# A change to a kernel

A Trainium2 kernel in Tile for eight cores. Each change is traced through the code before it is run; then its result is given, and at the end why.

## The reference

~~~python
import numpy as np
import jax
import jax.numpy as jnp
def _softmax(x, axis=-1):
    return jax.nn.softmax(x, axis=axis)
def _gelu(x):
    return jax.nn.gelu(x, approximate=True)
def _silu(x):
    return jax.nn.silu(x)
def _sigmoid(x):
    return jax.nn.sigmoid(x)
def _layernorm(x, axis=-1, eps=1e-05):
    m = jnp.mean(x, axis=axis, keepdims=True)
    v = jnp.var(x, axis=axis, keepdims=True)
    return (x - m) / jnp.sqrt(v + eps)
def _scatter_add(tgt, idx, src, axis=0):
    return tgt.at[idx].add(src)
def _segment_sum(src, seg, n):
    return jax.ops.segment_sum(src, seg, n)
kernel_name = 'mk_seq_preln_d1_jaxref_r8_a2981b'
def setup_float32(seed: int=0):
    np.random.seed(seed)
    _w = jnp.asarray
    def _L0_attn_setup():
        import jax, jax.numpy as jnp
        import numpy as np
        D_K, D_MODEL, NUM_HEADS = (64, 128, 16)
        def _xavier(key, shape):
            fan_in, fan_out = (shape[-2], shape[-1])
            limit = float(np.sqrt(6.0 / (fan_in + fan_out)))
            return jax.random.uniform(key, shape, jnp.float32, -limit, limit)
        key = jax.random.key(0)
        kx, kq, kk, kv, ko = jax.random.split(key, 5)
        x = jax.random.normal(kx, (2, 256, D_MODEL), dtype=jnp.float32)
        w_q = _xavier(kq, (NUM_HEADS, D_MODEL, D_K))
        w_k = _xavier(kk, (NUM_HEADS, D_MODEL, D_K))
        w_v = _xavier(kv, (NUM_HEADS, D_MODEL, D_K))
        w_o = _xavier(ko, (NUM_HEADS * D_K, D_MODEL))
        return {'x': x, 'w_q': w_q, 'w_k': w_k, 'w_v': w_v, 'w_o': w_o}
    _L0_attn_in = _L0_attn_setup()
    def _L0_ffn_setup():
        import math
        import jax, jax.numpy as jnp
        import numpy as np
        B, S, D, F, E = (8, 256, 128, 512, 8)
        CAPACITY_FACTOR = 1.0
        key = jax.random.key(0)
        k1, k2, k3, k4 = jax.random.split(key, 4)
        x = jax.random.normal(k1, (B, S, D), dtype=jnp.float32)
        Wr = jax.random.normal(k2, (D, E), dtype=jnp.float32) * (1.0 / math.sqrt(D))
        W1 = jax.random.normal(k3, (E, D, F), dtype=jnp.float32) * (1.0 / math.sqrt(D))
        W2 = jax.random.normal(k4, (E, F, D), dtype=jnp.float32) * (1.0 / math.sqrt(F))
        return {'x': x, 'Wr': Wr, 'W1': W1, 'W2': W2}
    _L0_ffn_in = _L0_ffn_setup()
    _d = {'L0_attn_x': _L0_attn_in['x'], 'L0_attn_w_q': _L0_attn_in['w_q'], 'L0_attn_w_k': _L0_attn_in['w_k'], 'L0_attn_w_v': _L0_attn_in['w_v'], 'L0_attn_w_o': _L0_attn_in['w_o'], 'L0_ffn_Wr': _L0_ffn_in['Wr'], 'L0_ffn_W1': _L0_ffn_in['W1'], 'L0_ffn_W2': _L0_ffn_in['W2']}
    _x0 = _d['L0_attn_x']
    _d['L0_attn_x'] = jax.random.normal(jax.random.fold_in(jax.random.key(0), 1), (4, 1024, 128), dtype=_x0.dtype)
    del _x0
    return _d
def reference_float32(L0_attn_x, L0_attn_w_q, L0_attn_w_k, L0_attn_w_v, L0_attn_w_o, L0_ffn_Wr, L0_ffn_W1, L0_ffn_W2):
    def _L0_attn_ref(x, w_q, w_k, w_v, w_o):
        import jax, jax.numpy as jnp
        import numpy as np
        D_K, D_MODEL, NUM_HEADS = (64, 128, 16)
        def _xavier(key, shape):
            fan_in, fan_out = (shape[-2], shape[-1])
            limit = float(np.sqrt(6.0 / (fan_in + fan_out)))
            return jax.random.uniform(key, shape, jnp.float32, -limit, limit)
        scale = 1.0 / jnp.sqrt(jnp.asarray(D_K, dtype=jnp.float32))
        q = jnp.einsum('bsd,hdk->bhsk', x, w_q)
        k = jnp.einsum('bsd,hdk->bhsk', x, w_k)
        v = jnp.einsum('bsd,hdk->bhsk', x, w_v)
        scores = jnp.einsum('bhqk,bhmk->bhqm', q, k) * scale
        weights = jax.nn.softmax(scores, axis=-1)
        z = jnp.einsum('bhqm,bhmk->bhqk', weights, v)
        b, h, s, dk = z.shape
        z = jnp.transpose(z, (0, 2, 1, 3)).reshape(b, s, h * dk)
        z = jnp.einsum('bse,ed->bsd', z, w_o)
        return x + z
    def _L0_ffn_ref(x, Wr, W1, W2):
        import math
        import jax, jax.numpy as jnp
        import numpy as np
        B, S, D, F, E = (8, 256, 128, 512, 8)
        CAPACITY_FACTOR = 1.0
        b, s, d = x.shape
        t = b * s
        cap = max(math.ceil(t * CAPACITY_FACTOR / E), 1)
        xf = x.reshape(t, d)
        probs = jax.nn.softmax(xf.astype(jnp.float32) @ Wr, axis=-1)
        eidx = jnp.argmax(probs, axis=-1)
        p_tok = jnp.take_along_axis(probs, eidx[:, None], axis=1)[:, 0]
        onehot = jax.nn.one_hot(eidx, E, dtype=jnp.int32)
        rank_all = jnp.cumsum(onehot, axis=0) - onehot
        rank = jnp.take_along_axis(rank_all, eidx[:, None], axis=1)[:, 0]
        keep = rank < cap
        slot = jnp.where(keep, rank, cap)
        dispatch = jnp.zeros((E, cap + 1), dtype=jnp.int32).at[eidx, slot].set(jnp.arange(t, dtype=jnp.int32))
        valid = jnp.zeros((E, cap + 1), dtype=bool).at[eidx, slot].set(keep)
        dispatch = dispatch[:, :cap]
        valid = valid[:, :cap]
        xe = xf[dispatch]
        h = jnp.maximum(jnp.einsum('ecd,edf->ecf', xe, W1), 0.0)
        ye = jnp.einsum('ecf,efd->ecd', h, W2)
        pe = p_tok[dispatch]
        ye = ye * (pe * valid.astype(ye.dtype))[:, :, None]
        y = jnp.zeros((t, d), dtype=x.dtype).at[dispatch.reshape(-1)].add(ye.reshape(E * cap, d).astype(x.dtype))
        return y.reshape(b, s, d)
    x = L0_attn_x
    x = x + _L0_attn_ref(_layernorm(x, axis=-1), L0_attn_w_q, L0_attn_w_k, L0_attn_w_v, L0_attn_w_o)
    x = x + _L0_ffn_ref(_layernorm(x, axis=-1), L0_ffn_Wr, L0_ffn_W1, L0_ffn_W2)
    return x
_drawn_inputs = setup_float32
def setup_float32(seed=0):
    import zlib
    import numpy as np
    out = dict(_drawn_inputs(seed))
    spreads = {}
    factors = {}
    for name, (base, spread) in spreads.items():
        noise = np.random.default_rng([zlib.crc32(name.encode()), seed]).standard_normal(out[name].shape)
        drawn = base * np.exp(spread * noise) if base else spread * noise
        out[name] = jnp.asarray(drawn.astype(out[name].dtype))
    for name, factor in factors.items():
        out[name] = (out[name] * factor).astype(out[name].dtype)
    return out
def setup_inputs():
    return {k: jnp.asarray(v).astype(jnp.bfloat16) for k, v in setup_float32(0).items()}
def reference(**inputs):
    out = reference_float32(**{k: v.astype(jnp.float32) for k, v in inputs.items()})
    return jax.tree.map(lambda v: v.astype(jnp.bfloat16), out)
~~~

## The kernel

This version passes the check below. Parts that the changes do not touch are left out, as marked.

~~~python
import contextlib
import ml_dtypes
import numpy as np
import concourse.bass as bass
import concourse.tile as tile
from concourse import mybir
from concourse.libnrt import (
    PhysicalAddress,
    get_dma_mask_from_physical,
    logical_to_physical_core_id,
)
F32 = mybir.dt.float32
BF16 = mybir.dt.bfloat16
U32 = mybir.dt.uint32
ACTF = mybir.ActivationFunctionType
ALU = mybir.AluOpType
AX = mybir.AxisListType
POOL = mybir.EngineType.Pool
CHIP = [list(range(8))]
E_N = 8
S_BUFS, M_BUFS = 5, 3
CAP = 512.0
EPS = 1e-5
BIG = 1e25
def input_shard_spec():
    return {"L0_attn_x": (("core_a", "core_b"), None, None)}
def route(arm, target_rank):
    rank = arm.logical % 8
    lg = arm.logical - rank + target_rank
    pd = logical_to_physical_core_id(lg, arm.node_id_4, trn_type="TRN2")
    pa = PhysicalAddress.from_phys(pd)
    mask = get_dma_mask_from_physical(arm.pa.phys, pd)
    return pa, mask
class Clocks:
    def __init__(self, m, s):
        self.pe = self.dve = self.act = 0
        self.m, self.s = [0] * m, [0] * s
        self.mi = self.si = self.none = 0
        self.exps_left = 64
        self.use_s = False
    def slot_free(self, kind):
        m = self.m[self.mi % len(self.m)]
        if kind == "any" and self.exps_left == 0:
            return min(m, self.s[self.si % len(self.s)])
        return m
    def do_task(self, start, cost, kind):
        self.pe = start + cost
        self.use_s = (
            kind == "any" and self.exps_left == 0
            and self.s[self.si % len(self.s)] < self.m[self.mi % len(self.m)]
        )
    def pick(self):
        if self.exps_left == 0 and self.act + 480 < self.dve + 598:
            return "act"
        return "dve"
    def hold(self):
        if self.use_s:
            ref = (self.s, self.si % len(self.s))
            self.si += 1
        else:
            ref = (self.m, self.mi % len(self.m))
            self.mi += 1
        ref[0][ref[1]] = 1e9
        return ref
    def release(self, ref, eng, cost):
        t = max(getattr(self, eng), self.pe + 200) + cost
        setattr(self, eng, t)
        ref[0][ref[1]] = t + 150
        return t + 150
    def evac(self, eng, cost):
        if eng == "none":
            t = self.pe + 200 + cost
            ref = self.hold()
            ref[0][ref[1]] = t
            return t
        return self.release(self.hold(), eng, cost)
    def qk_start(self, ready):
        n = len(self.s)
        f = [self.s[(self.si + i) % n] for i in range(4)]
        return max(self.pe, ready, f[0], f[1], max(f[2], f[3]) - 380)
# ... lines 81 to 95 left out
def popcount(x):
    return bin(x).count("1")
def kernel(tc, ins, outs):
# ... lines 99 to 104 left out
    with (
        tc.sbuf_pool(name="const", bufs=1) as cp,
        tc.sbuf_pool(name="work", bufs=2) as wp,
        tc.sbuf_pool(name="exact", bufs=1) as fp,
        tc.psum_pool(name="psS", bufs=S_BUFS) as psS,
        tc.psum_pool(name="psM", bufs=M_BUFS) as psM,
    ):
        xt = cp.tile([128, 8, 128], BF16, name="xt")
        for hf, eng in ((0, nc.sync), (1, nc.scalar)):
            eng.dma_start(
                out=xt[:, 4 * hf:4 * hf + 4, :],
                in_=x_in[0, 512 * hf:512 * hf + 512, :].rearrange("(p j) d -> p j d", j=4),
# ... lines 117 to 120 left out
        wk = cp.tile([128, 8, 64], BF16, name="wk")
        wq = cp.tile([128, 8, 64], BF16, name="wq")
        wv = cp.tile([128, 8, 64], BF16, name="wv")
        for t, src in ((wk, wk_in), (wq, wq_in), (wv, wv_in)):
            nc.sync.dma_start(out=t[:], in_=src[bass.ds(spar * 8, 8), :, :].rearrange("h d k -> d h k"))
        wo = cp.tile([128, 4, 128], BF16, name="wo")
# ... lines 127 to 131 left out
        prevb = cp.tile([40, 129], BF16, name="prevb")
        nc.sync.dma_start(out=prevb[:], in_=tri[bass.ds(spid, 1), :, :].rearrange("o r m -> (o r) m"))
        wr = cp.tile([128, 8], BF16, name="wr")
        nc.sync.dma_start(out=wr[:], in_=wr_in[:, :])
        w1 = cp.tile([128, E_N, 512], BF16, name="w1")
        w2 = cp.tile([128, E_N, 4, 128], BF16, name="w2")
# ... lines 138 to 142 left out
        wka = cp.tile([128, 16, 64], BF16, name="wka")
        wqa = cp.tile([128, 16, 64], BF16, name="wqa")
        wva = cp.tile([128, 16, 64], BF16, name="wva")
        for t, src in ((wka, wk_in), (wqa, wq_in), (wva, wv_in)):
            nc.sync.dma_start(out=t[:], in_=src[:, :, :].rearrange("h d k -> d h k"))
        woa = cp.tile([128, 8, 128], BF16, name="woa")
        nc.sync.dma_start(out=woa[:], in_=wo_in[:, :].rearrange("(g p) d -> p g d", p=128))
        ppar = nc.gpsimd.partition_id() % 2
        ident = cp.tile([128, 128], BF16, name="ident")
        nc.gpsimd.memset(ident[:], 1.0)
        nc.gpsimd.affine_select(
            out=ident[:], in_=ident[:], compare_op=ALU.is_equal, fill=0.0, base=0,
            pattern=[[-1, 128]], channel_multiplier=1,
        )
        vaug = [cp.tile([128, 8, 2, 65], BF16, name=f"vaug{i}") for i in range(4)]
        for v in vaug:
            nc.gpsimd.memset(v[:, :, :, 64:65], 1.0)
        lst = cp.tile([128, 128], BF16, name="lst")
        nc.gpsimd.memset(lst[:], 1.0)
        nc.gpsimd.affine_select(
            out=lst[:], in_=lst[:], compare_op=ALU.is_gt, fill=0.0, base=0,
            pattern=[[1, 128]], channel_multiplier=-1,
        )
        iota8 = cp.tile([128, 8], U32, name="iota8")
        nc.gpsimd.iota(iota8[:], pattern=[[1, 8]], base=0, channel_multiplier=0, allow_small_or_imprecise_dtypes=True)
        epst = cp.tile([128, 1], F32, name="epst")
        nc.vector.memset(epst[:], EPS)
        sel = cp.tile([128, 5, 128], BF16, name="sel")
        nc.vector.memset(sel[:], 0.0)
        for j in range(5):
            nc.vector.memset(sel[:, j, j:j + 1], 1.0)
        sim = Clocks(M_BUFS, S_BUFS)
        psend = cp.tile([128, 4, 128], BF16, name="psend")
        precv = cp.tile([128, 4, 128], BF16, name="precv")
        cnt_send = cp.tile([5, 8], BF16, name="cnt_send")
        cnt_recv = cp.tile([40, 8], BF16, name="cnt_recv")
        osend = cp.tile([128, 4, 128], BF16, name="osend")
        orecvA = cp.tile([128, 8, 3, 128], BF16, name="orecvA")
        orecvB = cp.tile([128, 8, 1, 128], BF16, name="orecvB")
        cnt_send2 = cp.tile([5, 8], BF16, name="cnt_send2")
        cnt_recv2 = cp.tile([40, 8], BF16, name="cnt_recv2")
        osend2 = cp.tile([128, 4, 128], BF16, name="osend2")
        orecv2 = cp.tile([128, 8, 4, 128], BF16, name="orecv2")
        okn = cp.tile([1, 1], F32, name="okn")
        flag = cp.tile([1, 1], mybir.dt.int32, name="flag")
        nc.gpsimd.memset(orecvA[:], 0.0)
        nc.gpsimd.memset(orecvB[:], 0.0)
        def mslot(shape, dt, name):
            if sim.use_s:
                t = psS.tile([128, 4, 128], F32, name="S", tag="S")
                return t[:] if len(shape) == 3 and shape[1] == 4 else t[:, :shape[1], :]
            return psM.tile(shape, dt, name=name, tag="M")[:]
        xn = cp.tile([128, 8, 128], BF16, name="xn")
        xnTt = cp.tile([128, 2, 512], BF16, name="xnT")
        xnT = [xnTt[:, i, :] for i in range(2)]
        xnTo = cp.tile([128, 512], BF16, name="xnTo")
        bown = cp.tile([128, 4, 128], F32, name="bown")
        base = [cp.tile([128, 2, 128], F32, name=f"base{j}") for j in range(4)]
        lnt = []
        for hf in range(2):
            lnt.append([
                cp.tile(shp, F32, name=f"ln{hf}{i}") for i, shp in enumerate(([128, 4, 6], [128, 4, 2], [128, 4], [128, 4], [128, 4]))
            ])
        def ln1_stats(hf, js):
            st = lnt[hf][0]
            for j in js:
                nc.vector.bn_stats(st[:, j, :], xt[:, 4 * hf + j, :])
        def ln1_rstd(hf):
            st, mv, lnv, rstd, nb = lnt[hf]
            for j in range(4):
                nc.vector.bn_aggr(mv[:, j, :], st[:, j, :])
            nc.scalar.activation(lnv[:], mv[:, :, 1], ACTF.Ln, bias=epst[:])
            nc.scalar.activation(rstd[:], lnv[:], ACTF.Exp, scale=-0.5)
        def ln1_norm(hf, js):
            st, mv, lnv, rstd, nb = lnt[hf]
            if js[0] == 0:
                nc.vector.scalar_tensor_tensor(nb[:], mv[:, :, 0], -1.0, rstd[:], op0=ALU.mult, op1=ALU.mult)
                nc.scalar.activation(
                    xn[:, 4 * hf + 3, :], xt[:, 4 * hf + 3, :], ACTF.Identity, bias=nb[:, 3:4], scale=rstd[:, 3:4]
                )
            for j in js:
                b = 4 * hf + j
                nc.vector.tensor_scalar(
                    xn[:, b, :], xt[:, b, :], mv[:, j, 0:1], rstd[:, j:j + 1], op0=ALU.subtract, op1=ALU.mult
                )
        def ln1_tp(hf):
            tp = mslot([128, 4, 128], BF16, "tp")
            for j in range(4):
                nc.tensor.transpose(tp[:, j, :], xn[:, 4 * hf + j, :], ident[:])
            nc.vector.tensor_copy(xnT[hf].rearrange("d (j p) -> d j p", j=4), tp)
        def ln1_base():
          for j in range(4):
            for hf in range(2):
                nc.gpsimd.tensor_tensor(base[j][:, hf], xt[:, 4 * hf + j], xn[:, 4 * hf + j], op=ALU.add)
        woc = cp.tile([128, 4, 128], BF16, name="woc")
        wom = cp.tile([128, 4], F32, name="wom")
        last = {}
        def after(inst, name):
            tc.add_manual_dep(
                inst.ins, name,
                mybir.DependencyInfo(mybir.DependencyClass.NoSync, mybir.DependencyReason.SCHED_ONLY),
            )
        def centre_wo():
            i = nc.vector.tensor_reduce(wom[:], wo[:], axis=AX.X, op=ALU.add)
            after(i, last["part0"])
            nc.vector.tensor_scalar(wom[:], wom[:], 1.0 / 128, None, op0=ALU.mult)
            for g in range(4):
                i = nc.gpsimd.tensor_scalar(woc[:, g, :], wo[:, g, :], wom[:, g:g + 1], None, op0=ALU.subtract)
                after(i, last["pair0"])
        warm = cp.tile([128, 256], BF16, name="warm")
        nc.vector.memset(warm[:], 0.0)
        KT = [[cp.tile([128, 512], BF16, name=f"KT{i}_{c}") for c in range(2)] for i in range(4)]
        QT = [cp.tile([128, 2, 512], BF16, name=f"QT{i}") for i in range(4)]
        QL = [cp.tile([128, 2, 128], BF16, name=f"QL{i}") for i in range(4)]
        def hpw(w, hp):
            return w[:, 2 * hp:2 * hp + 2, :].rearrange("d h k -> d (h k)")
        def evac(eng, dst, src):
            if eng == "act":
                nc.scalar.copy(dst, src)
            else:
                nc.vector.tensor_copy(dst, src)
        def proj_kq(w, hp, dst, hf, eng="dve"):
            ps = mslot([128, 512], F32, "pj")
            nc.tensor.matmul(ps, lhsT=hpw(w, hp), rhs=xnT[hf], start=True, stop=True)
            evac(eng, dst, ps)
        def proj_v(hp, hf, eng="dve"):
            ps = mslot([128, 4, 128], F32, "pv")
            for j in range(4):
                nc.tensor.matmul(
                    ps[:, j, :], lhsT=xnT[hf][:, 128 * j:128 * j + 128], rhs=hpw(wv, hp), start=True, stop=True
                )
            evac(eng, vaug[hp][:, 4 * hf:4 * hf + 4, :, 0:64], ps.rearrange("p j (h k) -> p j h k", h=2))
        def last_q(hp):
            nc.gpsimd.tensor_copy(QL[hp][:, 0, :], QT[hp][:, bass.ds(ppar, 1), 384:512].rearrange("p o c -> p (o c)"))
            nc.gpsimd.tensor_copy(QL[hp][:, 1, :], QT[hp][:, bass.ds(1 - ppar, 1), 384:512].rearrange("p o c -> p (o c)"))
        rdy = {}
        def proj_task(hp, parts):
            for kind, hf in parts:
                yield 0, 264
                if kind == "k":
                    proj_kq(wk, hp, KT[hp][hf][:], hf)
                elif kind == "q":
                    proj_kq(wq, hp, QT[hp][:, hf, :], hf)
                else:
                    proj_v(hp, hf)
                rdy[kind, hp, hf] = sim.evac("dve", 598)
                if kind == "q" and ("q", hp, 1 - hf) in rdy:
                    last_q(hp)
        zb = [cp.tile([128, 512], BF16, name=f"zb{i}") for i in range(8)]
        rcs = cp.tile([128, 8, 8], F32, name="rcs")
        def qcols(hp, qb):
            if qb % 4 == 3:
                return QL[hp][:, qb // 4, :]
            return QT[hp][:, qb // 4, 128 * (qb % 4):128 * (qb % 4) + 128]
        def qk(hp, qb, kh):
            q = qcols(hp, qb)
            p = wp.tile([128, 2, 4, 128], BF16, name="P", tag="P", bufs=12)
            s = [psS.tile([128, 4, 128], F32, name="S", tag="S") for _ in range(2)]
            for k in range(4):
                for i in range(2):
                    nc.tensor.matmul(
                        s[i][:, k, :], lhsT=KT[hp][kh][64 * i:64 * i + 64, 128 * k:128 * k + 128],
                        rhs=q[64 * i:64 * i + 64, :], start=True, stop=True,
                    )
            for i in range(2):
                nc.scalar.activation(p[:, i], s[i][:], ACTF.Exp, scale=0.125)
            return p
        def pv_mms(o, hp, kh, p):
            for i in range(2):
                for k in range(4):
                    nc.tensor.matmul(
                        o[:, i, :], lhsT=p[:, i, k, :], rhs=vaug[hp][:, 4 * kh + k, i, :],
                        start=(kh == 0 and i == 0 and k == 0), stop=(kh == 1 and k == 3), skip_group_check=True,
                    )
        def pv_norm(o, hp, qb):
            rc = rcs[:, qb, 2 * hp:2 * hp + 2]
            nc.vector.reciprocal(rc, o[:, :, 64])
            nc.vector.tensor_tensor(
                zb[qb][:, 128 * hp:128 * hp + 128].rearrange("p (i k) -> p i k", i=2),
                o[:, :, 0:64], rc[:, :, None].to_broadcast([128, 2, 64]), op=ALU.mult,
            )
        oks = cp.tile([128, 8], F32, name="oks")
        okb = cp.tile([128, 8], BF16, name="okb")
        nc.gpsimd.memset(oks[:], 1.0)
        def in_range(dst, qb, also):
            sums = rcs[:, qb, :]
            t = wp.tile([128, 8], F32, name="rng")
            u = wp.tile([128, 8], F32, name="rng2")
            nc.gpsimd.tensor_scalar(t[:], sums, BIG, None, op0=ALU.is_le)
            nc.gpsimd.tensor_scalar(u[:], sums, 1.0 / BIG, None, op0=ALU.is_ge)
            nc.gpsimd.tensor_tensor(t[:], t[:], also, op=ALU.mult)
            nc.gpsimd.tensor_tensor(dst, t[:], u[:], op=ALU.mult)
        part = [cp.tile([128, 2, 128], F32, name=f"part{j}") for j in range(3)]
        OH = cp.tile([128, 4, 8], BF16, name="OH")
        hres = cp.tile([128, 4, 128], F32, name="hres")
        hpre = cp.tile([128, 4, 128], F32, name="hpre")
        ysb = [cp.tile([128, 128], F32, name=f"ysb{j}") for j in range(4)]
        zrdy = {}
        zT3 = cp.tile([128, 4, 128], BF16, name="zT3")
        hT3 = cp.tile([128, 128], BF16, name="hT3")
        hc = cp.tile([128, 2, 128], BF16, name="hc")
        def pre_last():
            st = wp.tile([128, 6], F32, name="st2")
            mv = wp.tile([128, 2], F32, name="mv2")
            hcf = cp.tile([128, 128], F32, name="hcf")
            nc.vector.bn_stats(st[:], hpre[:, 3, :])
            nc.vector.bn_aggr(mv[:], st[:])
            nc.gpsimd.tensor_scalar(hcf[:], hpre[:, 3, :], mv[:, 0:1], None, op0=ALU.subtract)
            nc.gpsimd.tensor_copy(hc[:, 0, :], hcf[:])
            nc.gpsimd.tensor_tensor(hc[:, 1, :], hcf[:], hc[:, 0, :], op=ALU.subtract)
        def z_last(hps):
            yield max(zrdy[3]), 66 * len(hps)
            tp = mslot([128, 4, 128], BF16, "ztp")
            for g in hps:
                nc.tensor.transpose(tp[:, g, :], zb[3][:, 128 * g:128 * g + 128], ident[:])
            nc.vector.tensor_copy(zT3[:, hps[0]:hps[-1] + 1, :], tp[:, hps[0]:hps[-1] + 1, :])
            r = sim.evac("dve", 68 + 66 * len(hps))
            if hps[-1] < 3:
                yield r, 330
                aT = mslot([128, 128], F32, "attnT")
                for i in range(2):
                    nc.tensor.matmul(aT, lhsT=hc[:, i, :], rhs=ident[:], start=(i == 0), stop=False, skip_group_check=True)
                last["ref"] = sim.hold()
            else:
                yield r, 66
                aT = last["aT"]
            for g in hps:
                nc.tensor.matmul(
                    aT, lhsT=woc[:, g, :], rhs=zT3[:, g, :], start=False, stop=(g == 3), skip_group_check=True
                )
            if hps[-1] < 3:
# ... lines 374 to 377 left out
        def attn_last():
            yield 0, 264
            a = mslot([128, 128], F32, "attn")
            for g in range(4):
                nc.tensor.matmul(a, lhsT=zT3[:, g, :], rhs=wo[:, g, :], start=(g == 0), stop=(g == 3))
            nc.vector.tensor_tensor(hres[:, 3, :], a, hpre[:, 3, :], op=ALU.add)
            sim.evac("dve", 202)
            last["prob"](ln_rstd(wp, hres[:, 3, :])[1])
        def z_attn(qb, then=None):
            yield max(zrdy[qb]), 264
            tp = mslot([128, 4, 128], BF16, "ztp")
            for g in range(4):
                nc.tensor.transpose(tp[:, g, :], zb[qb][:, 128 * g:128 * g + 128], ident[:])
            zT = wp.tile([128, 4, 128], BF16, name="zT")
            nc.vector.tensor_copy(zT[:], tp)
            r = sim.evac("dve", 331)
            yield r, 264
            a = mslot([128, 128], F32, "attn")
            for g in range(4):
                nc.tensor.matmul(a, lhsT=zT[:, g, :], rhs=wo[:, g, :], start=(g == 0), stop=(g == 3))
# ... lines 398 to 401 left out
            else:
                nc.vector.tensor_copy(psend[:, 3, :], a)
            r = sim.evac("dve", 200)
            if then is not None:
                then(r)
        def exact():
            pa = psM.tile([128, 4, 128], F32, name="fa", tag="M")[:]
            pb = psM.tile([128, 4, 128], F32, name="fb", tag="M")[:]
            ps = (pa, pb)
            nc.gpsimd.memset(orecv2[:], 0.0)
            fl = lambda ap: ap.rearrange("p a b -> p (a b)")
            h2 = fp.tile([128, 128], BF16, name="fh2")
            ysbx = fp.tile([128, 4, 128], F32, name="fy")
            qT = fp.tile([64, 4, 128], BF16, name="fqT")
            kT = fp.tile([64, 2, 512], BF16, name="fkT")
            vt = fp.tile([128, 8, 64], BF16, name="fv")
            pr = fp.tile([128, 2, 512], BF16, name="fpr")
            pT = fp.tile([128, 8, 128], BF16, name="fpT")
            zt = fp.tile([128, 64, 64], BF16, name="fz")
            m2 = fp.tile([128, 2], F32, name="fm2")
            nm = fp.tile([128, 1], F32, name="fnm")
            s2 = fp.tile([128, 2], F32, name="fs2")
            rs = fp.tile([128, 1], F32, name="frs")
            at = lambda t, i: t[:, bass.ds(i, 1), :].rearrange("p o d -> p (o d)")
            def transposes(src):
                for k in range(8):
                    nc.tensor.matmul(ps[k // 4][:, k % 4, :], lhsT=src(k), rhs=ident[:], start=True, stop=True)
                for hf in range(2):
                    nc.vector.tensor_copy(pT[:, 4 * hf:4 * hf + 4, :], ps[hf])
            with tc.For_i(0, 16) as h:
                nc.tensor.matmul(fl(pa)[0:64], lhsT=at(wqa, h), rhs=xnTo[:], start=True, stop=True)
                nc.vector.tensor_copy(fl(qT[:]), fl(pa)[0:64])
                for hf in range(2):
                    nc.tensor.matmul(fl(pb)[0:64], lhsT=at(wka, h), rhs=xnT[hf], start=True, stop=True)
                    nc.vector.tensor_copy(kT[:, hf, :], fl(pb)[0:64])
                for k in range(8):
                    nc.tensor.matmul(
                        fl(pa)[:, 64 * k:64 * k + 64], lhsT=xnT[k // 4][:, 128 * (k % 4):128 * (k % 4) + 128],
                        rhs=at(wva, h), start=True, stop=True,
                    )
                nc.vector.tensor_copy(fl(vt[:]), fl(pa))
                with tc.For_i(0, 4) as j:
                    for hf in range(2):
                        nc.tensor.matmul(fl(ps[hf]), lhsT=at(qT, j), rhs=kT[:, hf, :], start=True, stop=True)
                        nc.vector.tensor_reduce(m2[:, hf:hf + 1], fl(ps[hf]), axis=AX.X, op=ALU.max)
                    nc.vector.tensor_scalar(nm[:], m2[:, 0:1], m2[:, 1:2], -0.125, op0=ALU.max, op1=ALU.mult)
                    for hf in range(2):
                        nc.scalar.activation(
                            pr[:, hf, :], fl(ps[hf]), ACTF.Exp, bias=nm[:], scale=0.125, accum_out=s2[:, hf:hf + 1]
                        )
                    transposes(lambda k: pr[:, k // 4, 128 * (k % 4):128 * (k % 4) + 128])
# ... lines 453 to 457 left out
                    nc.vector.reciprocal(rs[:], rs[:])
                    nc.vector.tensor_scalar(at(zt, j * 16 + h), pa[:, 0, 0:64], rs[:], None, op0=ALU.mult)
            h2Tf = fp.tile([128, 128], BF16, name="fh2T")
            ohf = fp.tile([128, 8], F32, name="fohf")
            hsf = fp.tile([128, 4, 128], BF16, name="fhs")
            with tc.For_i(0, 4) as j:
# ... lines 464 to 467 left out
                mean, rstd = ln_rstd(fp, at(hres, j))
                nc.vector.tensor_scalar(h2[:], at(hres, j), mean, rstd, op0=ALU.subtract, op1=ALU.mult)
                nc.tensor.matmul(pb[:, 0, :], lhsT=h2[:], rhs=ident[:], start=True, stop=True)
                nc.vector.tensor_copy(h2Tf[:], pb[:, 0, :])
                nc.tensor.matmul(pa[:, 0, 0:8], lhsT=h2Tf[:], rhs=wr[:], start=True, stop=True)
                lgs = fp.tile([128, 8], F32, name="lgs")
                nc.vector.tensor_copy(lgs[:], pa[:, 0, 0:8])
# ... lines 475 to 478 left out
                with tc.For_i(0, E_N) as e:
                    for t in range(4):
                        nc.tensor.matmul(
                            pa[:, t, :], lhsT=w1v[:, bass.ds(e, 1), t, :].rearrange("d o p -> d (o p)"),
                            rhs=h2Tf[:], start=True, stop=True,
                        )
                    nc.scalar.activation(hsf[:], pa, ACTF.Relu)
                    for t in range(4):
                        nc.tensor.matmul(
# ... lines 488 to 490 left out
                    nc.vector.scalar_tensor_tensor(
                        acc, pb[:, 0, :], ohf[:, bass.ds(e, 1)], acc, op0=ALU.mult, op1=ALU.add
                    )
            own = fp.tile([5, 8], BF16, name="fown")
            counts(pb[:, 0, 0:8], own)
            nc.gpsimd.tensor_tensor(cnt_send2[:], own[:], orecv2[0:5, 0, 0, 0:8], op=ALU.add)
            exchange_counts(cnt_recv2, cnt_send2, s_cnt2)
            rk = pa[:, 0, 0:32].rearrange("p (j e) -> p j e", j=4)
            ranks_own(rk)
            ranks_prev(rk, cnt_recv2)
            kp = fp.tile([128, 4, 8], F32, name="fkp")
# ... lines 502 to 508 left out
        def fallback():
            n = mslot([128, 8], F32, "nok")
            nc.tensor.matmul(n[0:1, :], lhsT=prevb[:, 128:129], rhs=cnt_recv[:], start=True, stop=True)
            nc.vector.tensor_reduce(okn[:], n[0:1, :], axis=AX.X, op=ALU.min)
            nc.vector.tensor_scalar(flag[:], okn[:], 1023.5, None, op0=ALU.is_lt)
            val = nc.values_load(
                flag[0:1, 0:1], min_val=0, max_val=1,
                skip_runtime_bounds_check_because="the flag is the result of a comparison",
            )
            with tc.If(val != 0, preferred_fallthrough_block=True):
                exact()
        def ln_rstd(pool, h):
            st = pool.tile([128, 6], F32, name="st2")
            mv = pool.tile([128, 2], F32, name="mv2")
            nc.vector.bn_stats(st[:], h)
            nc.vector.bn_aggr(mv[:], st[:])
            lnv = pool.tile([128, 1], F32, name="lnv2")
            rstd = pool.tile([128, 1], F32, name="rstd2")
            nc.scalar.activation(lnv[:], mv[:, 1:2], ACTF.Ln, bias=epst[:])
            nc.scalar.activation(rstd[:], lnv[:], ACTF.Exp, scale=-0.5)
            return mv[:, 0:1], rstd[:]
        def onehot(pool, j, lg, ohf):
            mx = pool.tile([128, 8], F32, name="mx")
            nc.vector.max(mx[:], lg)
            mi = pool.tile([128, 8], U32, name="mi")
            nc.vector.max_index(mi[:], mx[:], lg)
            blk = OH[:, j:j + 1, :] if isinstance(j, int) else OH[:, bass.ds(j, 1), :]
            blk = blk.rearrange("p o e -> p (o e)")
            nc.vector.tensor_tensor(blk, iota8[:], mi[:, 0:1].to_broadcast([128, 8]), op=ALU.is_equal)
            eng = nc.vector if pool is fp else nc.gpsimd
            eng.tensor_copy(ohf, blk)
            return mx[:, 0:1]
        def weight(pool, j, lg, mx, ohf, scale=None):
            nmx = pool.tile([128, 1], F32, name="nmx")
            nc.vector.tensor_scalar(nmx[:], mx, -1.0 if scale is None else scale, None if scale is None else -1.0,
                                    op0=ALU.mult, **({} if scale is None else {"op1": ALU.mult}))
            ex = pool.tile([128, 8], F32, name="ex")
            se = pool.tile([128, 1], F32, name="se")
# ... lines 547 to 549 left out
            pb = pool.tile([128, 1], F32, name="prob")
# ... lines 551 to 557 left out
        def moe(j, hready):
            nc.vector.tensor_tensor(hres[:, j, :], hpre[:, j, :], precv[:, j, :], op=ALU.add)
            mean, rstd = ln_rstd(wp, hres[:, j, :])
            h2 = wp.tile([128, 128], BF16, name="h2")
# ... lines 562 to 566 left out
            h2T = wp.tile([128, 128], BF16, name="h2T", bufs=3)
# ... lines 568 to 572 left out
            lgs = wp.tile([128, 8], F32, name="lgs")
            nc.vector.tensor_copy(lgs[:], lg)
            sim.evac("dve", 75)
            ohf = wp.tile([128, 8], F32, name="ohf", bufs=3)
# ... lines 577 to 584 left out
        def moe_last(r):
# ... lines 586 to 588 left out
            ohf = wp.tile([128, 8], F32, name="ohf", bufs=3)
            mx = onehot(wp, 3, lg, ohf[:])
            lgs = wp.tile([128, 8], F32, name="lgs")
# ... lines 592 to 601 left out
        def window():
            return sim.exps_left == 0 and "oh3" not in rdy
        yps = {}
        def experts_masked(j, hT, oh_ready):
            hm = wp.tile([128, 8, 128], BF16, name="hm")
# ... lines 607 to 620 left out
            for o in ["u0", "u1", "u2", "d0", "u3", "d1", "u4", "d2", "u5", "d3", "u6", "d4", "u7", "d5", "d6", "d7"]:
                e = int(o[1])
                if o[0] == "u":
# ... lines 624 to 627 left out
                    hs[e] = wp.tile([128, 4, 128], BF16, name="hs", tag="hs", bufs=18)
# ... lines 629 to 648 left out
        def combine(j):
            src = yps[j][0] if j in yps else ysb[j][:]
            nc.vector.scalar_tensor_tensor(
                osend[:, j, :], src, cf[:, j:j + 1], hres[:, j, :], op0=ALU.mult, op1=ALU.add
            )
            if j in yps:
                sim.release(yps[j][1], "dve", 263)
            else:
                sim.dve += 263
        def experts(j, h2T, hT_ready, ohf):
            hs, hsr = {}, {}
            def up(e):
                ps = mslot([128, 4, 128], F32, "hT")
                for t in range(4):
                    nc.tensor.matmul(ps[:, t, :], lhsT=w1v[:, e, t, :], rhs=h2T[:], start=True, stop=True)
                hs[e] = wp.tile([128, 4, 128], BF16, name="hs", tag="hs", bufs=18)
                eng = "act" if window() else sim.pick()
                if eng == "act":
                    nc.scalar.activation(hs[e][:], ps, ACTF.Relu)
                else:
                    nc.vector.tensor_scalar(hs[e][:], ps, 0.0, None, op0=ALU.max)
                hsr[e] = sim.evac(eng, 598 if eng == "dve" else 480)
            def select(y, e):
                acc = ysb[j][:]
                for i in range(2):
                    if e + i == 0:
                        nc.vector.tensor_scalar(acc, y[:, 0, :], ohf[:, 0:1], None, op0=ALU.mult)
                    else:
                        nc.vector.scalar_tensor_tensor(
                            acc, y[:, i, :], ohf[:, e + i:e + i + 1], acc, op0=ALU.mult, op1=ALU.add
                        )
            held = []
            def down(e):
# ... lines 682 to 684 left out
                elif hold:
                    full = mslot([128, 4, 128], F32, "y")
                    y = full[:, 0:2, :]
                    held.append(full[:, 2:4, :])
                    sim.evac("none", 4000)
                else:
                    y = mslot([128, 2, 128], F32, "y")
                for i in range(2):
                    for t in range(4):
# ... lines 694 to 699 left out
                else:
                    select(y, e)
                    sim.evac("dve", 526)
            order = ["u0", "u1", "u2", "d0", "u3", "u4", "d2", "u5", "u6", "d4", "u7", "d6"]
            for o in order:
# ... lines 705 to 712 left out
        cf = cp.tile([128, 4], F32, name="cf")
        OHp = cp.tile([128, 4, 8], F32, name="OHp")
        bc = lambda ap, n: ap[:, None, :].to_broadcast([ap.shape[0], n, 8])
        def counts(cps, dst):
            for j in range(4):
                nc.tensor.matmul(cps, lhsT=sel[:, j, :], rhs=OH[:, j, :], start=(j == 0), stop=False)
            nc.tensor.matmul(cps, lhsT=sel[:, 4, :], rhs=okb[:], start=False, stop=True)
            nc.vector.tensor_copy(dst[:], cps[0:5, :])
        def ranks_own(rk):
            for j in range(4):
                nc.tensor.matmul(
                    rk, lhsT=lst[:], rhs=bc(OH[:, j, :], 4), start=(j == 0), stop=False, skip_group_check=True
                )
                if j < 3:
                    nc.tensor.matmul(
                        rk[:, j + 1:4, :], lhsT=ident[:], rhs=bc(OH[:, j, :], 3 - j),
                        start=False, stop=False, skip_group_check=True,
                    )
        def ranks_prev(rk, recv):
            nc.tensor.matmul(
                rk, lhsT=prevb[:, 0:128], rhs=bc(recv[:], 4), start=False, stop=True, skip_group_check=True
            )
        def ranks():
            yield rdy["oh"], 30
            cps = mslot([128, 8], F32, "cps")
            counts(cps, cnt_send)
            r = sim.evac("dve", 73)
            exchange_counts(cnt_recv, cnt_send, s_cnt)
            while deferred:
                deferred.pop(0)()
            yield 0, 120
            rk = mslot([128, 4, 8], F32, "rk")
            ranks_own(rk)
            sim.evac("none", 3500)
            yield r + 1800, 150
            ranks_prev(rk, cnt_recv)
            kp = cp.tile([128, 4, 8], F32, name="kp")
            sim.dve = max(sim.dve, sim.pe + 200) + 400
            for js in (slice(0, 3), slice(3, 4)):
                nc.vector.scalar_tensor_tensor(
                    kp[:, js, :], rk[:, js, :], CAP, OHp[:, js, :], op0=ALU.is_lt, op1=ALU.mult
                )
                nc.vector.tensor_reduce(cf[:, js], kp[:, js, :], axis=AX.X, op=ALU.add)
# ... lines 756 to 760 left out
        PA = 4
# ... lines 762 to 765 left out
        ) as cc:
            s_cnt, s_outA, s_outB, s_cnt2, s_out2 = cc.sems[PA:PA + 5]
            def send_pair(j):
                n = None
                for arm in tc.SwitchCoreId([POOL], n=256):
                    rank = arm.logical % 8
                    pa, mask = route(arm, rank ^ 1)
                    n = popcount(mask) if n is None else n
                    assert n == popcount(mask)
                    cc.remote_dma(
                        precv[:, j, :], psend[:, j, :], remote_sem=cc.sems[j],
                        pid=pa.pnc, routing_id=pa.rid, dma_engine_mask=mask,
                    )
                cc.wait_inc(cc.sems[j], n, acquire=[precv[:]])
            def exchange_counts(recv, send, sem):
                inc = cc.remote_dma_broadcast_einops(
                    recv[:], send[:], remote_sem=sem, repeat="R p f -> S (R p) f"
                )
                cc.wait_inc(sem, inc, acquire=[recv[:]])
# ... lines 785 to 804 left out
            def add(prio, gen):
                try:
                    tasks.append([prio, gen, next(gen)])
                except StopIteration:
                    pass
                tasks.sort(key=lambda t: t[0])
            def pair_done(j):
                def go(r):
                    o = lambda t, r: t[:, bass.ds(r, 1), :].rearrange("p o d -> p (o d)")
                    nc.gpsimd.tensor_copy(psend[:, j, :], o(part[j], 1 - ppar))
                    i = nc.gpsimd.tensor_tensor(hpre[:, j, :], o(part[j], ppar), o(base[j], ppar), op=ALU.add)
                    send_pair(j)
                    for b in (j,) if j < 2 else (2, 3):
                        nc.gpsimd.tensor_copy(bown[:, b, :], o(base[b], ppar))
                    if j == 1:
                        last["pair0"] = i.ins.name
                        centre_wo()
                    if j == 0:
                        nc.gpsimd.tensor_copy(xnTo[:], o(xnTt, ppar))
                    add(22, moe(j, r + 1500))
                return go
            def last_pre(r):
                send_pair(3)
                nc.gpsimd.tensor_tensor(hpre[:, 3, :], bown[:, 3, :], precv[:, 3, :], op=ALU.add)
                pre_last()
            def last_own(r):
                add(7, moe_last(r))
            then = {4: pair_done(0), 5: pair_done(1), 6: pair_done(2), 7: last_pre}
            units = [(0, 0, 0), (0, 1, 0), (0, 2, 0), (0, 0, 1), (0, 1, 1), (0, 2, 1), (0, 4, 0), (0, 4, 1)]
            seq = [(1, (0, 4, 1)), (2, (0, 4)), (3, (0, 4)), (2, (1,)), (3, (1,))]
            seq += [(hp, (5,)) for hp in range(4)] + [(hp, (2,)) for hp in range(1, 4)]
            seq += [(hp, (qb,)) for qb in (6, 7, 3) for hp in range(4)]
            for hp, qbs in seq:
                for qb in qbs:
                    units += [(hp, qb, 0), (hp, qb, 1)]
            P, eprev = {}, {}
            with tc.manual_schedule(engines={mybir.EngineType.PE, mybir.EngineType.DVE}):
                wps = psS.tile([128, 4, 128], F32, name="S", tag="S")
                for _ in range(16):
                    nc.tensor.matmul(
                        wps[:, 0:2, :].rearrange("p a b -> p (a b)"), lhsT=warm[:, 0:128], rhs=warm[:],
                        start=True, stop=True,
                    )
                ln1_stats(0, range(4))
                ln1_rstd(0)
                ln1_stats(1, range(3))
                ln1_norm(0, range(3))
                ln1_stats(1, [3])
                ln1_rstd(1)
                ln1_tp(0)
                proj_kq(wq, 0, QT[0][:, 0, :], 0, "act")
                ln1_norm(1, [0])
                proj_kq(wk, 0, KT[0][0][:], 0, "dve")
                rdy["k", 0, 0] = rdy["q", 0, 0] = 0
                ln1_norm(1, [1, 2])
                ends = sim.do_qk(0)
                for u, e in zip(units[:2], ends):
                    P[u] = qk(*u)
                    eprev[u] = e
                ln1_tp(1)
                sim.pe += 220
                sim.mi += 4
            ln1_base()
            stack = contextlib.ExitStack()
            stack.enter_context(tc.manual_schedule(engines={mybir.EngineType.PE}))
            if True:
                pend = []
                def unit_ready(u):
                    hp, qb, kh = u
                    k = [("k", hp, kh)] + [("q", hp, h) for h in ((0, 1) if qb % 4 == 3 else (qb // 4,))]
                    return max(rdy[x] if x in rdy else 1e12 for x in k)
                def pv_ready(hp):
                    return max(rdy.get(("v", hp, h), 1e12) for h in range(2))
                def pv_task(hp, qb, ready):
                    p0, p1 = P.pop((hp, qb, 0)), P.pop((hp, qb, 1))
                    last = (hp, qb) == (3, 3)
                    if last:
                        yield ready[0], 264
                        o = mslot([128, 2, 65], F32, "O")
                        pv_mms(o, hp, 0, p0)
                        sim.evac("none", 1000)
                        yield ready[1], 264
                        pv_mms(o, hp, 1, p1)
                        pv_norm(o, hp, qb)
                        r = max(sim.dve, sim.pe + 200) + 290
                        sim.dve = r
                        zrdy[qb].append(r + 150)
                    else:
                        yield max(ready[1], pv_ready(hp)), 528
                        o = mslot([128, 2, 65], F32, "O")
                        pv_mms(o, hp, 0, p0)
                        pv_mms(o, hp, 1, p1)
                        pv_norm(o, hp, qb)
                        zrdy.setdefault(qb, []).append(sim.evac("dve", 290))
                    n = len(zrdy[qb])
                    if qb == 3:
                        if n == 4:
                            in_range(okb[:], 3, oks[:])
                        if n == 3:
                            add(7, z_last([0, 1, 2]))
                        elif n == 4:
                            add(7, z_last([3]))
                    elif n == 4:
                        in_range(oks[:], qb, oks[:])
                        add(10 if qb == 7 else 20, z_attn(qb, then.get(qb)))
                sim.dve = sim.pe + 500
# ... lines 911 to 918 left out
                while ui < len(units) or tasks or pend:
# ... lines 920 to 924 left out
                    if ui < len(units):
                        grp = units[ui:ui + 2]
                        st = sim.qk_start(max(unit_ready(u) for u in grp))
                        if st < 1e11:
                            best = (st, None)
                    if best is None or best[0] > sim.pe + 40:
                        for t in tasks:
                            r0 = t[2][0]() if callable(t[2][0]) else t[2][0]
                            st = max(sim.pe, r0, sim.slot_free(t[2][2] if len(t[2]) > 2 else "m"))
                            if best is None or (best[0] > sim.pe + 40 and st < best[0] - 40):
                                best = (st, t)
                    st, t = best
                    if t is None:
                        ends = sim.do_qk(st)
                        for u, e in zip(grp, ends):
# ... lines 940 to 957 left out
~~~

## The check

Each version is built for the chip and then run in the instruction-level simulator with its race detector on. The run must end, and the outputs must be finite and agree with the reference within bounds. A version can fail by a data race, a semaphore race, a deadlock, NaN or inf, wrong values, a read of memory that it has not written, or a refusal by the build. The simulator fills memory that was never written with NaN and refuses most reads of bytes that still belong to an earlier tile. Tile gives a tile its slot at its first write; tiles of one tag take their slots in the order in which the code first writes them, while other ready work may be reordered; a deadlock over slots is found when the kernel is built. The race detector takes semaphore waits and drains, with what follows from them, as order. Queue order serves between TensorE's matmuls and transposes, except in the row-tile case below; on another engine it does not order a compute instruction's write after an earlier compute instruction's read, whatever the distance. It also counts as data races, when nothing orders them, two engines on one PSUM bank and 32-partition quadrant, reads included; two matmuls from different row tiles of one tiling mode into one bank and quadrant; and two Pool instructions in which different Q7 cores both read or both write the same 16 partitions, the cores being counted from each operand's start partition. A wait on an engine's compute instruction covers its earlier compute instructions. Most reads of SBUF or PSUM bytes last written under another tensor's name are refused, padding included.

## Change 1, to the kernel above

~~~diff
--- before.py
+++ after.py
@@ -305,7 +305,7 @@
                         rhs=q[64 * i:64 * i + 64, :], start=True, stop=True,
                     )
             for i in range(2):
-                nc.scalar.activation(p[:, i], s[i][:], ACTF.Exp, scale=0.125)
+                nc.scalar.activation(p[:, i], s[i][:], ACTF.Exp, scale=12.5)
             return p
         def pv_mms(o, hp, kh, p):
             for i in range(2):
~~~

### Trace

1. There is one hunk. In `qk`, `nc.scalar.activation(p[:, i], s[i][:], ACTF.Exp, scale=0.125)` becomes `scale=12.5`. It touches the values in `p` (tag "P", bf16 [128,2,4,128]) and everything computed from them. Shapes, tags, PSUM banks, semaphores and instruction counts stay as they were.

2. Legality and order. The scale is still an fp32 immediate; the Trainium skill gives ACTIVATE as func(scale*in+bias). PE still writes `s[i]`, ACT still reads it, and PE later reads `p`. No dependency edge moves, so this line opens no new race or slot wait.

3. Size of the scores. Weights are uniform with limit sqrt(6/192)=0.177, variance 0.0104. A normalised row of 128 gives q and k a variance near 1.33. A dot product over 64 has variance about 64*1.33*1.33=114, standard deviation about 10.7. At 0.125 that is 1.3 and harmless. At 12.5 it is about 133, and fp32 exp overflows above 88.7. About a quarter of the entries become inf, and many others underflow to 0.

4. First trip, unit (0,0,0) with (0,0,1). `pv_mms` sums 1024 keys per query into `o`. Column 64 multiplies the ones of `vaug`, so it is a sum of non-negative terms with inf among them: inf. Columns 0 to 63 mix +inf, -inf and 0 times finite values: inf or NaN. `nc.vector.reciprocal(rc, o[:, :, 64])` gives 0, and inf*0 makes `zb` NaN. A middle unit (2,6,0) and the last (3,3,1) behave alike. The fast path is ruined; does its result remain the output?

5. The range test. `in_range` reads `rcs`. For a reciprocal of 0, `is_le BIG` gives 1 and `is_ge 1.0 / BIG` gives 0, so the product is 0. A sum that underflowed to 0 gives inf, and `is_le` gives 0. Column 64 never mixes signs, so it is not NaN. `oks` carries the flag over the query blocks, and `in_range(okb[:], 3, oks[:])` finishes it.

6. The vote. `counts` puts the sum of `okb` over 128 partitions into row 4 of `cnt_send`. With all good, eight cores would add to 1024 per column. Here the total is far below 1023.5, so `flag` is 1. Each core receives all eight sets through `exchange_counts`, so the sum behind the branch should be common to all; the fill of `prevb` column 128 is left out. A split vote, with some cores waiting alone on `s_cnt2`, is not suggested by the printed lines.

7. Could NaN reach the vote? Logits from NaN rows enter `nc.vector.max` and `max_index`; `OH` is the result of `is_equal`, so it is 0 or 1. Separate `sel` columns keep the rows of `cps` apart, and okb is finite. The vote is clean.

8. Does `exact` use the right numbers? It has its own `ACTF.Exp, bias=nm[:], scale=0.125` with the maximum subtracted, so the diff does not reach it. Its inputs `xnTo`, `xnT`, `wqa`, `wka`, `wva` do not come from the fast exponentials. `zt` is written for every `j * 16 + h`, 64 slots. The first matmul into `pa` has start=True, so NaN left in the bank is overwritten, not added.

9. Leftover NaN. `cnt_send2` adds `own` and `orecv2[0:5, 0, 0, 0:8]`, zeroed by `nc.gpsimd.memset(orecv2[:], 0.0)`. `cnt_recv2`, `osend2` and `orecv2` are separate from the fast path's buffers. `hres` is read at j in the second loop; its rewriting, the start of `acc`, and the final output write are in left-out parts of exact and its surroundings, so they are not judged.

10. Space is unchanged, as the fallback was already built. What is new at run time is that `exact` executes, with its loops and second exchange. Its printed reads of `fa`, `fb`, `kT`, `vt` and `pr` each follow a write under the same name.

11. Weighing. Inf and NaN in the fast path are certain, but the printed range test turns them into a flag, and the fallback recomputes with the true scale. The riskiest access is the reuse of `hres` and PSUM holding NaN; start=True closes the PSUM side. The alternative is that non-finite intermediates are themselves refused. Since the stated condition concerns finite, correct outputs, a pass through the fallback is forecast, with NaN as the main rival.

Verdict before the run: it passes the check (chance of passing: 57 in 100).

### Result

The version produced NaN or inf.

~~~text
concourse.bass_interp.WorkerFailure: Worker process crashed during simulation: 1 (exit code 1), 2 (exit code 1), 3 (exit code 1), 4 (exit code 1), 5 (exit code 1), 6 (exit code 1), 7 (exit code 1), 8 (exit code 1)
Worker 1 raised bass_rust.NonfiniteError: dt.float32@S_313_set:[[512, 128], [1, 512]]_acted has 16632 nonfinite elements, 25.37841796875%
(The other workers' errors are in this exception's `raised`, and on stderr.)
~~~

## Why change 1 failed

Another version passed the same check. Against the failing version (the hunks that bear on the fault; 6 others are left out):

~~~diff
--- before.py
+++ after.py
@@ -305,7 +319,7 @@
                         rhs=q[64 * i:64 * i + 64, :], start=True, stop=True,
                     )
             for i in range(2):
-                nc.scalar.activation(p[:, i], s[i][:], ACTF.Exp, scale=12.5)
+                nc.scalar.activation(p[:, i], s[i][:], ACTF.Exp, bias=-SHIFT, scale=0.125)
             return p
         def pv_mms(o, hp, kh, p):
             for i in range(2):
~~~

`nc.scalar.activation(p[:, i], s[i][:], ACTF.Exp, scale=12.5)` feeds the exponential arguments a hundred times too large. The weights have variance (6/192)/3 = 0.0104, so q and k entries have variance near 1.33 and a 64-term score has a standard deviation near 10.7. Scaled by 12.5 that is about 133.

fp32 exp overflows above 88.7, which here means a raw score above 7.1, or 0.665 standard deviations. About 25.3 % of a normal distribution lies beyond that. The message counts 16632 of 128 × 512 = 65536 elements, 25.378 %, in a float32 result named `S_…_acted`. That is the Exp of one "S" tile, refused as it is computed.

The deciding rule shows in the message, and the check's list of failures names NaN or inf without tying it to an output: a non-finite value that an ACTIVATE computes fails, whatever later code does with it.

The repair's `bias=-SHIFT, scale=0.125` removes it. Arguments then have a spread near 1.33 around -SHIFT, a constant whose value is not printed. This is a cure, since 0.125 is the reference's 1/sqrt(64); the unshifted 0.125 of the first kernel also passed.

On a chip (not run) the printed code is built to survive this: a sum above `BIG` fails `in_range`, the vote sets `flag`, and `exact()` recomputes with `scale=0.125` and the maximum subtracted, so as far as the printed lines go only the checker objects.

The trace in hindsight. Step 11 went wrong. Step 3 had already put about a quarter of the entries at inf, which matches the 25.378 % of the message. Step 11 then set this aside with "Since the stated condition concerns finite, correct outputs" and ranked non-finite intermediates as a mere rival. It assumed that the check looks only at the end. The check asks for finite outputs, but its list of failures also names NaN or inf without saying where, and the message shows that an inf written by the Exp is refused before any range test can run.

Steps 5 to 10 follow `in_range`, the vote and `exact`. Their arithmetic holds where recounted (8 × 128 = 1024, 64 slots in `zt`), but they describe what comes after the refusal. No separate second fault was named.

To carry over. When a change rescales the argument of an exponential, work out the share of arguments above 88.7. Where the check refuses inf on the way, a later range test with a fallback does not rescue the version.
